# A change to a kernel

A Trainium2 kernel in raw Bass. Each change is traced through the code before it is run; then its result is given, and at the end why.

## The inputs

From the reference program:

~~~python
kernel_name = 'mk_macaron_d1_jaxref_r4_9d4e77'
~~~

The reference program's inputs, by name, type and shape:

~~~text
L0_attn_x: float32 [8, 512, 256]
L0_attn_weight: float32 [4096, 256]
L0_ffn_wqkv: float32 [2, 256, 1536]
L0_ffn_q_scale: float32 [2, 64]
L0_ffn_k_scale: float32 [2, 64]
L0_ffn_wo: float32 [2, 512, 256]
L0_ffn_ln_g: float32 [2, 256]
L0_ffn_ln_b: float32 [2, 256]
L0_ffn_w1: float32 [2, 256, 1364]
L0_ffn_b1: float32 [2, 1364]
L0_ffn_w2: float32 [2, 682, 256]
L0_ffn_b2: float32 [2, 256]
~~~

## The kernel

This version passes the check below. Parts that the changes do not touch are left out, as marked.

~~~python
from contextlib import ExitStack
import numpy as np
import concourse.bass as bass
from concourse import mybir
ALU = mybir.AluOpType
ACT = mybir.ActivationFunctionType
AX = mybir.AxisListType
F32 = mybir.dt.float32
F32R = mybir.dt.float32r
P = 128
B, N, D = 8, 512, 256
NT = N // P
KD = D // P
HEADS, DH = 8, 64
PAIRS = HEADS // 2
INNER = HEADS * DH
HID = int(D * 4 * 2 / 3)
FJ = HID // P
HR = HID - FJ * P
# ... lines 20 to 22 left out
LAYERS = 2
ROUNDS = LAYERS * B
UNITS = HEADS
GH = 16
# ... lines 27 to 30 left out
PE_STEPS = ("S0 -g3 -a2 S1 -w0 -a3 S2 -g4 T0 S3 -w1 T1 S4 -a4 -w2 T2 A0 S5 A1 T3 S6 -w3 T4 S7 A2 A3 +z0 +z1 -w4 "
            "-g5 T5 +q0 +k0 A4 T6 +k1 -w5 +q1 A5 W0 T7 A6 +q2 W1 A7 +Q0 +k2 +K0 W2 W3 B +K1 +k3 +Q1 +q3 +Q2 +v0 "
            "+v1 +v2 n0 n1 +v3 +Q3 g0 a0 +K2 g1 a1 +K3 g2").split()
ACT_STEPS = ("-G2 -G3 E0 -u2 E1 i0 E2 i2 H0 -G4 H1 E3 i1 -u3 H2 E4 O0 H3 E5 -u4 E6 H4 O1 +zh0 +zh1 E7 -G5 +sq0 H5 "
             "-u5 +sk0 H6 +sq1 +sk1 H7 O2 f0 +sq2 O3 f1 +Qc0 +Kc0 +sk2 +sk3 +Qc1 +sq3 +vh0 +vh1 +Qc2 +Kc1 nh0 nh1 "
             "G0 f2 +vh2 +vh3 +Qc3 +Kc2 u0 G1 +Kc3 u1").split()
DVE_STEPS = ("X0 -y2 X1 R0 X2 i0 R1 L0 X3 i2 -y3 R2 L1 -y4 X4 i1 R3 L2 X5 R4 L3 X6 X7 P0 R5 L4 P1 R6 +zl0 +zl1 L5 "
             "-y5 +rq0 R7 +rk0 L6 +ss0 -F -e +rk1 +ss1 +rq1 L7 +c0 P2 f0 P3 f1 +rq2 +c1 +rk2 x +ss2 l +rk3 r +rq3 "
             "j +ss3 nl0 nl1 B +c2 y0 f2 +Y +c3 y1").split()
POOL_STEPS = ("-ul1 N0 -ul2 N1 N2 N3 -ul3 N4 -ul4 N5 N6 -ul5 N7 +d0 +p0 +b0 +p1 +b1 +d1 +b2 +d2 +p2 s +b3 +d3 +p3 "
# ... lines 41 to 46 stand in the diff
    for token in table:
        ahead = (token[0] == "+") - (token[0] == "-")
        if ahead > 0 and not nxt or ahead < 0 and not prev:
            continue
        name = token.lstrip("+-")
        kind = name.rstrip("0123456789")
        yield kind, int(name[len(kind):] or 0), n + ahead
def unit(u):
    pair, half = u // 2, u % 2
# ... lines 56 to 60 left out
def rotary_tables():
    f = np.float32
    half = np.arange(0, DH, 2, dtype=f)
# ... lines 64 to 78 left out
def build(nc, ctx, x, g_w, wqkv, q_scale, k_scale, wo, ln_g, ln_b, w1, b1, w2, b2, tables, out):
    def sb(name, shape, dt=F32, c=ctx):
        return c.enter_context(nc.sbuf_tensor(name, shape, dt))
    def sem(name):
        return ctx.enter_context(nc.semaphore(name))
    def need(eng, s, value):
        if isinstance(value, int) and value <= 0:
            return
        eng.wait_ge(s, value)
# ... lines 88 to 91 left out
    def f32(ap):
        return ap.bitcast(F32)
# ... lines 94 to 106 left out
    ident = sb("ident", [P, P])
# ... lines 108 to 114 left out
    wqkv_s = [sb(f"wqkv_{s}", [P, KD, 3 * INNER], F32R) for s in ("hi", "lo")]
    wo_s = [sb(f"wo_{s}", [P, PAIRS, D], F32R) for s in ("hi", "lo")]
    w1_s = [sb(f"w1_{s}", [P, KD, W1_GROUPS * P], F32R) for s in ("hi", "lo")]
    w2_s = [sb(f"w2_{s}", [P, FJ + 1, D], F32R) for s in ("hi", "lo")]
# ... lines 119 to 122 left out
    gn = sb("gn", [P, NT, D])
    gy0 = [sb(f"gy_{s}", [P, NT, D], F32R) for s in ("hi", "lo")]
    gst = sb("gst", [P, NT, 6])
# ... lines 126 to 131 stand in the diff
        st0 = sb("st0", [P, B * NT, 6], c=first)
        mv0 = sb("mv0", [P, B * NT, 2], c=first)
        ve0 = sb("ve0", [P, B * NT], c=first)
# ... lines 135 to 144 stand in the diff
    m2 = [turned_sin[:, w, :] for w in range(2)]
    squares = sb("squares", [P, 2, INNER], c=ffn_mem)
    sq = [squares[:, w, :] for w in range(2)]
# ... lines 148 to 172 stand in the diff
    flat_w2 = [w_[:].rearrange("p k d -> p (k d)") for w_ in w2_s]
    gy = [[y_[:] for y_ in gy0], [w_[:, 0:NT * D].rearrange("p (t d) -> p t d", d=D) for w_ in flat_w2]]
    goT = [[w_[:, r * KD * N:(r + 1) * KD * N].rearrange("p (c n) -> p c n", n=N) for w_ in flat_w1]
# ... lines 176 to 178 left out
    gaz = [[w_[:, side * N:(side + 1) * N] for side in range(2)] for w_ in flat_wo]
    half_rows = [slice(side * P // 2, (side + 1) * P // 2) for side in range(2)]
    ge = sb("ge", [P, 4, N], c=glb_mem)
# ... lines 182 to 188 stand in the diff
    TB = [psum[:, 2, :], psum[:, 3, :]]
    AV = psum[:, 4, :]
# ... lines 191 to 203 left out
    S = {n: sem(n) for n in names}
    def stage_end(eng, k):
        eng.drain().then_inc(S["stage"], 1)
        eng.wait_ge(S["stage"], 5 * (k + 1))
    block = ctx.enter_context(nc.Block())
# ... lines 209 to 215 stand in the diff
            a_round(n0 + 2 + j)
        a_round(n0 + B - 1, switch=2 * call + 1)
        a_round(n0 + B, load=2 * call + 1, layer=1)
        with eng.Fori(0, B - 2) as j:
            a_round(n0 + B + 1 + j, final=B * (call + 1), layer=1)
# ... lines 221 to 228 stand in the diff
        return wbuf[c % 2][:, 0:G_COLS * D]
    def w_base(stage):
        return stage * (W_A + W_F) + (G_CHUNKS if stage >= 2 else 0)
    G_BASE = 2 * (W_A + W_F)
# ... lines 233 to 235 left out
    def weights_done(eng, k):
        eng.wait_ge(S["w_lo"], k)
    G_STEPS = GH * NT
# ... lines 239 to 252 left out
    LAG_OUT = 5 - (NT - 1)
    LAG_ADD = 11 - (NT - 1)
# ... lines 255 to 261 stand in the diff
        for b in range(B):
            sp.dma_start(x_all[:, b * NT:(b + 1) * NT, :], tokens(x, b)).then_inc(S[f"x0_in{b}"], 16)
        def chunk(k, dst_src):
            if k >= 2:
                sp.wait_ge(S["w_lo"], k - 1)
            for dst, src in dst_src:
                sp.dma_start(dst, src).then_inc(S[f"w_in{k % 2}"], 16)
        def w_qkv(stage):
            l, k = stage % LAYERS, w_base(stage)
            if stage:
                sp.wait_ge(S["dve_rq"], NT * B * stage)
                sp.wait_ge(S["dve_rk"], NT * B * stage)
            sp.dma_start(rope[:], tables).then_inc(S["w_small"], 16)
            for i, ap in enumerate((q_scale, k_scale)):
                sp.dma_start(qks[:, i, :], ap[l:l + 1, :].to_broadcast([P, DH])).then_inc(S["w_small"], 16)
            for kt in range(KD):
                chunk(k + kt, [(w_buf(k + kt), wqkv[l, kt * P:(kt + 1) * P, :])])
# ... lines 279 to 285 left out
        def w_vectors(stage):
# ... lines 287 to 290 left out
            for c in range(2):
                lo = HID * (1 - c)
                sp.dma_start(b1v[:, c, 0:FJ], b1[l, lo:lo + FJ * P].rearrange("(j p) -> p j", p=P)
                             ).then_inc(S["w_small"], 16)
                p0 = P // 2 * (1 - c)
# ... lines 296 to 312 left out
        def x_ahead(m, stored):
            waits = [(S["pe_z"], KD * m)]
            if stored is not None:
                waits.append((S["x_stored"], stored))
            need_apart(sp, *waits)
            sp.dma_start(xnext[:], tokens(stream, m)).then_inc(S["x_in"], 16)
# ... lines 319 to 321 left out
        def shift(m):
# ... lines 323 to 327 left out
            sp.dma_start(nrm[0:1, 1:NT, P:D], xmid[P - 1:P, 0:NT - 1, P:D]).then_inc(S["shift_in"], 16)
        def x_old(m, call):
            need_apart(sp, (S["pe_n"], KD * (m + 1)))
            before_ = x if call == 0 else x_mid[1]
            sp.dma_start(nrm[:], tokens(before_, m - call * ROUNDS - B)).then_inc(S["xold_in"], 16)
        def keep(m, final, call):
            need_apart(sp, (S["dve_w2"], 2 * m + 2))
            if final:
                after = x_mid[0] if call == 0 else out
                sp.dma_start(tokens(after, m - call * ROUNDS - B), xmid[:]).then_inc(S["x_stored"], 16)
            else:
                sp.dma_start(tokens(stream, m + B), xmid[:]).then_inc(S["x_stored"], 16)
# ... lines 340 to 342 left out
        for call in range(2):
            def first(n, call=call):
                x_ahead(n, None)
# ... lines 346 to 378 left out
            if call == 0:
                sp.sem_inc(S["g_out"], 1)
                for c in range(2, G_CHUNKS):
                    w_g(c)
                sp.wait_ge(S["x_stored"], 16 * ROUNDS)
                def store(b, r):
                    need_apart(sp, (S["g_acc"], NT * GH * (b + 1)))
                    sp.dma_start(tokens(x_mid[1], b), gx[r][:]).then_inc(S["g_sum"], 16)
# ... lines 387 to 405 stand in the diff
        nc.gpsimd.memset(mask[:], 0.0)
# ... lines 407 to 419 left out
        for half in range(2):
            cols = slice(half * B * NT // 2, (half + 1) * B * NT // 2)
            pool.wait_ge(S["x0_var"], half + 1)
            nc.gpsimd.tensor_tensor(rs0[:, cols], ve0[:, cols], half0[:, cols], ALU.pow).then_inc(S["x0_rs"], 1)
# ... lines 424 to 431 stand in the diff
                if kind == "d":
                    pool.wait_ge(S["dve_rk"], NT * m + i + 1)
                    nc.gpsimd.tensor_tensor(m1[1][i % 2], m1[1][i % 2], m2[1], ALU.add).then_inc(S["pool_k"], 1)
                if kind == "p":
                    pool.wait_ge(S["dve_ssq"], NT * m + i + 1)
                    need(pool, S["dve_scale"], m)
                    nc.gpsimd.tensor_tensor(rinv[:, i, :], ssq[:, i, :], minus_half[:], ALU.pow
                                            ).then_inc(S["pool_r"], 1)
                if kind == "N":
                    need_apart(pool, (S["dve_rz"], UNITS * m + i + 1))
                    heads, blocks = unit(i)
                    for side, h in enumerate(heads):
                        for b, t in enumerate(blocks):
                            a = P if t == 0 else 0
                            pu = probs[:, i % 3, 2 * side + b, a:]
                            last = nc.gpsimd.tensor_scalar(pu, pu, rz[:, h, t:t + 1], 1.0, ALU.mult, ALU.mult)
                    last.then_inc(S["pool_n"], 1)
                if kind == "s":
                    pool.wait_ge(S["dve_var"], m + 1)
                    nc.gpsimd.tensor_tensor(rs[:], ve[:], minus_half[:, 0:NT], ALU.pow).then_inc(S["pool_rs"], 1)
                if kind == "ul":
                    hr = gate[:, i % 2, :] if i < FJ else hid_r[:]
                    pool.wait_ge(S["act_u"], (FJ + 1) * m + i + 1)
                    nc.gpsimd.tensor_tensor(hid[1][:, i % 2, :], hr, f32(hid[0][:, i % 2, :]), ALU.subtract
                                            ).then_inc(S["pool_u"], 1)
# ... lines 457 to 459 left out
        for call in range(2):
            def first(n):
                some_steps(n - 1, False, True, 1)
# ... lines 463 to 471 left out
            if call == 0:
                def sequence(b, r, which):
                    for k in g_steps(which, TAIL):
                        if k < G_STEPS:
                            pool.wait_ge(S["g_hi"], G_STEPS * b + k + 1)
                            if which != "first" or k >= 4:
                                pool.wait_ge(S["g_o"], KD * (G_STEPS * b + k - 3))
                            nc.gpsimd.tensor_tensor(ges[1][:, k % 4, :], ge[:, k % 4, :], f32(ges[0][:, k % 4, :]),
                                                    ALU.subtract).then_inc(S["g_lo"], 1)
                        if k == NEXT_POW and which != "last":
                            power("g_var", "g_rs", b + 1)
# ... lines 483 to 488 stand in the diff
    def _(act):
        copy = nc.scalar.copy
        def split_hi(k, outs):
            chunk_in(act, k)
            for o, i, scale in outs:
                if scale is None:
                    last = copy(o, i)
                else:
                    last = nc.scalar.activation(o, i, ACT.Copy, scale=scale)
            last.then_inc(S["w_hi"], 1)
        def w_qkv(stage, kt):
            k = w_base(stage)
            for name in ("pe_q", "pe_k", "pe_v"):
                need(act, S[name], NT * B * stage)
            split_hi(k + kt, [(wqkv_s[0][:, kt, :], w_buf(k + kt), None)])
        def w_o(stage):
            k = w_base(stage)
            need(act, S["pe_wo"], PAIRS * B * stage)
            if stage == LAYERS:
                act.wait_ge(S["g_s"], G_STEPS * B)
# ... lines 509 to 522 left out
        def start(stage):
            weights_done(act, w_base(stage) + W_A)
        for kt in range(KD):
# ... lines 526 to 555 stand in the diff
                    heads, blocks = unit(i)
                    for side, h in enumerate(heads):
# ... lines 558 to 563 left out
                if kind == "H":
# ... lines 565 to 567 left out
                    copy(pT[:, i % 2, 0, 0:w], TB[0][:, 0:w]).then_inc(S["act_p"], 1)
                if kind == "O":
                    act.wait_ge(S["pe_av"], UNITS * m + 2 * i + 2)
                    need(act, S["pe_wo"], PAIRS * m + i - 1)
                    copy(oT[0][:, i % 2, :], PAIR[i % 2]).then_inc(S["act_av"], 1)
                if kind == "nh":
# ... lines 574 to 576 left out
                    copy(nT[0][:, i, :], TB[i]).then_inc(S["act_n"], 1)
                if kind == "G":
                    p0, s = (0, P) if i < FJ else (P // 2, HR)
# ... lines 580 to 583 left out
                    b1 = b1t[layer if load is None or m == n else 0]
                    nc.scalar.activation(gate[0:s, i % 2, :], UB[p0:p0 + s, :], ACT.Gelu,
                                         bias=b1[p0:p0 + s, 2 * i:2 * i + 1]).then_inc(S["act_gate"], 1)
                if kind == "u":
# ... lines 588 to 590 left out
                    copy(hid[0][:, i % 2, :], hr).then_inc(S["act_u"], 1)
# ... lines 592 to 603 left out
        def turned(b, pp):
            act.wait_ge(S["g_t"], GH * b + 2 * pp + 1)
            need(act, S["g_s"], G_STEPS * b + 8 * (pp - 1))
            copy(gaz[pp % 2][0][half_rows[0], :], TB[0][half_rows[0], :])
            copy(gaz[pp % 2][1][half_rows[1], :], TB[0][half_rows[1], :]).then_inc(S["g_tc"], 1)
            act.wait_ge(S["g_t"], GH * b + 2 * pp + 2)
            copy(gaT[pp % 2], TB[1]).then_inc(S["g_tc"], 1)
        for call in range(2):
            def first(n):
                some_steps(n - 1, False, True, 1)
            def a_round(n, prev=True, nxt=True, load=None, switch=None, final=0, layer=0):
                some_steps(n, prev, nxt, None, load, switch, layer)
            def last(m, final, call=call):
# ... lines 617 to 621 left out
                    turned(0, 0)
                stage_end(act, 1 + 2 * call)
# ... lines 624 to 630 stand in the diff
                        if k % 8 == 2 and k < G_STEPS:
                            pp = k // 8 + 1
                            if pp < GH // 2:
# ... lines 634 to 636 left out
                        if k < G_STEPS:
                            h, t = k // NT, k % NT
                            act.wait_ge(S["g_s"], G_STEPS * b + k + 1)
                            if which != "first" or k >= 4:
                                act.wait_ge(S["g_lo"], G_STEPS * b + k - 3)
# ... lines 642 to 644 left out
                        if kk is not None and kk % NT == NT - 1:
                            h = kk // NT
                            for half in range(KD):
                                act.wait_ge(S["g_o"], KD * (NT * (GH * c + h) + NT - 1) + half + 1)
                                need(act, S["g_w"], GH * c + h - 1)
                                copy(goT[h % 2][0][:, half, :], psum[:, 4 + half, :]).then_inc(S["g_ohi"], 1)
                        if k == NEXT_HI and which != "last":
                            y_hi(b + 1, 1 - r)
                        if which == "first" and k % 8 == W_G:
                            w_g(k // 8)
# ... lines 655 to 660 stand in the diff
                sequences(act, sequence)
                stage_end(act, 2)
    @block.vector
    def _(dve):
        V = nc.vector
        H0 = B * NT // 2
        for half in range(2):
# ... lines 668 to 671 left out
            dve.wait_ge(S["x0_stats"], H0 * (2 * half + 1))
            for t in range(half * H0, (half + 1) * H0):
                V.bn_aggr(mv0[:, t, :], st0[:, t, :]).then_inc(S["x0_stats"], 1)
            dve.wait_ge(S["x0_stats"], H0 * (2 * half + 2))
# ... lines 676 to 694 left out
        def w_qkv(stage, kt):
            k = w_base(stage)
            split_lo(k + kt, [(wqkv_s[1][:, kt, :], wqkv_s[0][:, kt, :], w_buf(k + kt), None)])
            dve.wait_ge(S["rope_ok"], stage + 1)
# ... lines 699 to 712 left out
        def biases(stage):
            dve.wait_ge(S["bias_mm"], stage + 1)
            b1 = b1t[stage % LAYERS]
            V.tensor_tensor(b1[:, 0:2 * FJ], b1[:, 0:2 * FJ], AV[:, 0:2 * FJ], ALU.add)
            for c, p0 in enumerate((P // 2, 0)):
                col = slice(2 * FJ + c, 2 * FJ + c + 1)
                last = V.tensor_tensor(b1[p0:p0 + HR, col], b1[p0:p0 + HR, col], AV[p0:p0 + HR, col], ALU.add)
# ... lines 720 to 727 stand in the diff
        for w_ in w2_s:
            V.memset(f32(w_[:, FJ, :]), 0.0)
# ... lines 730 to 734 left out
        w_rope(0)
        for kt in range(KD):
# ... lines 737 to 754 stand in the diff
                    h232 = "p (h s d) -> p h s d"
                    sin = rope[:, 2 * w + 1, i].rearrange("p (s d) -> p s d", s=2)
                    V.tensor_tensor(m2[w].rearrange(h232, h=HEADS, s=2), src.rearrange(h232, h=HEADS, s=2)[:, :, ::-1, :],
                                    sin.unsqueeze(1).to_broadcast([P, HEADS, 2, DH // 2]), ALU.mult
                                    ).then_inc(S[("dve_rq", "dve_rk")[w]], 1)
                if kind == "ss":
                    for w in range(2):
                        dve.wait_ge(S[("act_sq", "act_sk")[w]], NT * m + i + 1)
# ... lines 763 to 766 left out
                    V.tensor_scalar(ssq[:, i, :], ssq[:, i, :], 1e-24, None, ALU.max).then_inc(S["dve_ssq"], 1)
# ... lines 768 to 773 left out
                if kind == "Y":
# ... lines 775 to 777 left out
                    V.tensor_scalar(rq[:, 1], rinv[:, :, 0:HEADS], -QK_SCALE, None, ALU.mult).then_inc(S["dve_scale"], 1)
                if kind == "X":
                    heads, blocks = unit(i)
                    for side, h in enumerate(heads):
                        waits = [(S["pe_s"], 2 * (UNITS * m + i) + side + 1)]
# ... lines 783 to 797 left out
                if kind == "R":
# ... lines 799 to 801 left out
                    V.reciprocal(rz[:, hs, ts], zs[:, hs, ts]).then_inc(S["dve_rz"], 1)
                if kind == "L":
# ... lines 804 to 806 left out
                    V.tensor_copy(pT[:, i % 2, 1, 0:w], TB[1][:, 0:w]).then_inc(S["dve_p"], 1)
                if kind == "P":
                    dve.wait_ge(S["act_av"], PAIRS * m + i + 1)
# ... lines 810 to 847 left out
                if kind == "y":
# ... lines 849 to 854 left out
                    b1 = b1t[layer if load is None or m == n else 0]
# ... lines 856 to 899 left out
        def normalise(b, dst, src, s_rs, done):
# ... lines 901 to 904 left out
            last.then_inc(S[done], 1)
        def y_lo(b, r):
            dve.wait_ge(S["g_yhi"], b + 1)
            V.tensor_tensor(gy[r][1].rearrange("p t d -> p (t d)"), gn[:].rearrange("p t d -> p (t d)"),
                            f32(gy[r][0].rearrange("p t d -> p (t d)")), ALU.subtract).then_inc(S["g_ylo"], 1)
# ... lines 910 to 918 left out
        for call in range(2):
            def first(n):
                some_steps(n - 1, False, True, 1)
            def a_round(n, prev=True, nxt=True, load=None, switch=None, final=0, layer=0):
                some_steps(n, prev, nxt, None, load, switch, final, layer)
            def last(m, final, call=call):
# ... lines 925 to 939 left out
                if call == 0:
                    dve.wait_ge(S["pe_p"], 2 * UNITS * ROUNDS)
                    pack(0, 0, 0)
                some_steps(m + 1, True, False, -1, final=final, layer=1, part=slice(4, None))
                stage_end(dve, 1 + 2 * call)
# ... lines 945 to 951 stand in the diff
                        if k < G_STEPS:
                            dve.wait_ge(S["g_exp"], G_STEPS * b + k + 1)
                            if which != "first" or k >= 4:
                                dve.wait_ge(S["g_o"], KD * (G_STEPS * b + k - 3))
# ... lines 956 to 963 left out
                        if kk is not None and kk % NT == NT - 1:
                            h = kk // NT
                            V.reciprocal(grz[:, h, :], gz[:, h, :]).then_inc(S["g_rz"], 1)
                            for half in range(KD):
                                dve.wait_ge(S["g_ohi"], KD * (GH * c + h) + half + 1)
                                V.tensor_tensor(goT[h % 2][1][:, half, :], psum[:, 4 + half, :],
                                                f32(goT[h % 2][0][:, half, :]), ALU.subtract).then_inc(S["g_olo"], 1)
                        c, q, kk = back(b, r, which, k, LAG_ADD)
                        if kk is not None and kk % NT == NT - 1:
                            h = kk // NT
                            dve.wait_ge(S["g_w"], GH * c + h + 1)
                            dve.wait_ge(S["g_rz"], GH * c + h + 1)
# ... lines 976 to 981 left out
                        if kk == G_STEPS - 1:
                            dve.wait_ge(S["g_acc"], NT * GH * (c + 1))
# ... lines 984 to 988 left out
                        if kk == G_STEPS - 1:
                            dve.wait_ge(S["g_out"], 16 * c + 1)
                            normalise(c, gout, gx[q], "g_rs2", "g_z")
                        if which != "last":
                            if k == NEXT_ST:
                                dve.wait_ge(S["g_in"], 16 * (b + 2))
                                statistics(b + 1, gx[1 - r], "g_st", "g_mv")
# ... lines 996 to 1001 stand in the diff
                        if which == "first" and k % 8 == W_G:
                            w_g(k // 8)
                        if which == "last" and k == W_NEXT:
# ... lines 1005 to 1010 stand in the diff
                stage_end(dve, 2)
    def banks_of(kind, i):
        if kind in "qkv":
# ... lines 1014 to 1016 left out
        if kind in "Ww":
# ... lines 1018 to 1020 left out
    def bank_before(bank, kind, i, first_n, last_n, n=None):
# ... lines 1022 to 1024 left out
        at = [(k, j) for k, j, _ in line].index((kind, i))
        for back in range(1, 3 * len(line)):
            turns, place = divmod(at - back, len(line))
            k, j, ahead = line[place]
            behind = ahead + turns - line[at][2]
# ... lines 1030 to 1033 left out
    def _(pe):
        mm, turn = nc.tensor.matmul, nc.tensor.transpose
        stage_end(pe, 0)
        def three(out_, lhs, rhs, start, stop, **kw):
            mm(out_, lhs[0], rhs[0], start=start, stop=False, **kw)
            mm(out_, lhs[1], rhs[0], start=False, stop=False, **kw)
            return mm(out_, lhs[0], rhs[1], start=False, stop=stop, **kw)
        def start(stage):
            weights_done(pe, w_base(stage) + W_A)
        def bank_free(bank, kind, i, m, call):
            n0 = call * ROUNDS
            found = bank_before(bank, kind, i, n0, n0 + ROUNDS - 1, m if isinstance(m, int) else None)
# ... lines 1046 to 1052 stand in the diff
                need(pe, S["dve_rq"], NT * c + j + 1)
            if k == "k":
                need(pe, S["dve_rk"], NT * c + j + 1)
            if k == "v":
                need(pe, S["act_v"], NT * c + j + 1)
            if k == "Q":
                need(pe, S["act_qt"], NT * c + j + 1)
            if k == "K":
                need(pe, S["act_kt"], NT * c + j + 1)
            if k == "S":
                need(pe, S["dve_s"], 2 * (UNITS * c + j) + side + 1)
            if k == "T":
                need(pe, S[("act_p", "dve_p")[side]], UNITS * c + j + 1)
            if k == "n":
                need(pe, S["dve_nlo"], KD * c + j + 1)
            if k == "A":
                need(pe, S["dve_av"], PAIRS * c + j // 2 + 1)
            if k == "a" or k == "g" and j == FJ:
                need(pe, S["dve_hid"], (FJ + 1) * c + j + 1)
            if k == "g" and j < FJ:
                need(pe, S["act_gate"], (FJ + 1) * c + j + 1)
            if k == "W":
                need(pe, S["dve_wo"], 2 * c + 2)
            if k == "w":
                need(pe, S["dve_w2"], 2 * c + 2)
        def biases(stage):
# ... lines 1079 to 1082 left out
            pe.wait_ge(S["dve_av"], PAIRS * B * stage + 3)
            for j in range(FJ + 1):
                s = P if j < FJ else HR
                for c in range(2):
                    lo = HID * (1 - c) + j * P
                    p0 = P // 2 * (1 - c) if j == FJ else 0
                    for kt in range(KD):
# ... lines 1090 to 1104 stand in the diff
                    if fresh_qkv is not None:
                        weights_done(pe, w_base(fresh_qkv) + KD)
                        fresh_qkv = None
# ... lines 1108 to 1114 stand in the diff
                if kind in "QK":
                    w = "QK".index(kind)
                    if w == 0:
                        pe.wait_ge(S["pool_q"], NT * m + i + 1)
# ... lines 1119 to 1125 stand in the diff
                    if i == 0:
                        pe.wait_ge(S["act_qt"], NT * (m + 1))
# ... lines 1128 to 1145 left out
                if kind == "A":
                    heads, blocks = unit(i)
                    p, cols = i // 2, turned_columns(blocks[0])
                    if i == 0:
                        pe.wait_ge(S["act_v"], NT * (m + 1))
                    pe.wait_ge(S["act_p"], UNITS * m + i + 1)
                    pe.wait_ge(S["dve_p"], UNITS * m + i + 1)
                    for j in sorted({j for j, _ in cols}):
                        at = [k for k, (j_, _) in enumerate(cols) if j_ == j]
# ... lines 1155 to 1161 left out
                if kind == "W":
# ... lines 1163 to 1165 left out
                    pe.wait_ge(S["dve_av"], PAIRS * m + i + 1)
# ... lines 1167 to 1176 left out
                if kind in "ga":
# ... lines 1178 to 1184 left out
                    for kt in range(KD):
                        lo = (i if c else FJ + i) * P
# ... lines 1187 to 1203 left out
        def turn_pair(b, pp):
            pe.wait_ge(S["g_pack"], 4 * b + pp // 2 + 1)
# ... lines 1206 to 1212 left out
        for call in range(2):
            def first(n, call=call):
                some_steps(n - 1, False, True, call, 1)
# ... lines 1216 to 1219 left out
            def last(m, final, call=call):
                some_steps(m + 1, True, False, call, -1, table=PE_DRAIN, part=slice(0, -1))
                if call == 0:
                    turn_pair(0, 0)
                some_steps(m + 1, True, False, call, -1, table=PE_DRAIN, part=slice(-1, None))
# ... lines 1225 to 1234 stand in the diff
                                turn_pair(b + 1, 0)
                        if k < G_STEPS:
                            h, t = k // NT, k % NT
                            if k % 8 == 0:
                                pe.wait_ge(S["g_tc"], GH * b + 2 * (h // 2) + 2)
                            if which != "first" or k >= 2:
                                pe.wait_ge(S["g_exp"], G_STEPS * b + k - 1)
# ... lines 1242 to 1244 left out
                        if kk is not None:
                            h, t = kk // NT, kk % NT
                            pe.wait_ge(S["g_lo"], G_STEPS * c + kk + 1)
# ... lines 1248 to 1253 left out
                        if kk is not None and kk % NT == NT - 1:
# ... lines 1255 to 1258 left out
                            for half in range(KD):
                                pe.wait_ge(S["g_olo"], KD * (GH * c + h) + half + 1)
# ... lines 1261 to 1269 stand in the diff
INPUTS = ["L0_attn_x", "L0_attn_weight", "L0_ffn_wqkv", "L0_ffn_q_scale", "L0_ffn_k_scale", "L0_ffn_wo",
          "L0_ffn_ln_g", "L0_ffn_ln_b", "L0_ffn_w1", "L0_ffn_b1", "L0_ffn_w2", "L0_ffn_b2"]
# ... lines 1272 to 1279 left out
        args.append(nc.dram_tensor(name, a.shape, mybir.dt.from_np(a.dtype), kind="ExternalInput").ap())
# ... lines 1281 to 1286 left out
~~~

## The check

Each version is built for the chip and then run in the instruction-level simulator with its race detector on. The run must end, and the outputs must be finite and agree with the reference within bounds. A version can fail by a data race, a semaphore race, a deadlock, NaN or inf, wrong values, a read of memory that it has not written, or a refusal by the build. The simulator fills memory that was never written with NaN and refuses most reads of bytes that still belong to an earlier tile.

## Change 1, to the kernel above

~~~diff
--- before.py
+++ after.py
@@ -41,6 +41,18 @@
               "ul0").split()
 PE_DRAIN = "-g3 -a2 -w0 -a3 -g4 -w1 -a4 -g5 -w2 -w3 -w4 -w5".split()
 ACT_DRAIN = "-G2 -G3 -u2 -G4 -u3 -G5 -u4 -u5".split()
+AHEAD_PE = {22: "+z0 +z1", 27: "+q0", 28: "+k0", 29: "+q1", 30: "+k1", 35: "+Q0", 36: "+q2", 37: "+K0", 38: "+k2",
+            43: "+Q1", 44: "+q3", 45: "+K1", 46: "+k3", 51: "+v0", 52: "+Q2", 53: "+v1", 54: "+K2", 55: "+v2",
+            56: "+Q3", 57: "+v3", 58: "+K3"}
+AHEAD_ACT = {23: "+zh0 +zh1", 28: "+sq0", 29: "+sk0", 30: "+sq1", 31: "+sk1", 36: "+Qc0", 37: "+sq2", 38: "+Kc0",
+             39: "+sk2", 44: "+Qc1", 45: "+sq3", 46: "+Kc1", 47: "+sk3", 52: "+vh0", 53: "+Qc2", 54: "+vh1",
+             55: "+Kc2", 56: "+vh2", 57: "+Qc3", 58: "+vh3", 59: "+Kc3"}
+AHEAD_DVE = {23: "+zl0", 24: "+zl1", 28: "+rq0", 29: "+rk0", 30: "+ss0", 31: "+rq1", 32: "+rk1", 33: "+ss1",
+             34: "+c0", 36: "+c1", 37: "+rq2", 39: "+rk2", 40: "+ss2", 45: "+rq3", 47: "+rk3", 48: "+ss3",
+             49: "+c2", 53: "+c3", 54: "+Y"}
+AHEAD_POOL = {29: "+b0", 30: "+d0", 31: "+p0", 32: "+b1", 33: "+d1", 34: "+p1", 38: "+b2", 40: "+d2", 41: "+p2",
+              46: "+b3", 48: "+d3", 49: "+p3"}
+AHEAD_ORDER = " ".join(AHEAD_PE.values()).replace("+", "").split()
 def steps(table, n, prev, nxt, only=None, part=slice(None)):
     if only is not None:
         table = [token for token in table if (token[0] == "+") - (token[0] == "-") == only][part]
@@ -126,6 +138,17 @@
     gmv = sb("gmv", [P, NT, 2])
     gve = sb("gve", [P, NT])
     grs = sb("grs", [P, NT])
+    ssq = sb("ssq", [P, NT, 2 * HEADS])
+    rinv = sb("rinv", [P, NT, 2 * HEADS])
+    rq = sb("rq", [P, 2, NT, HEADS])
+    mx = sb("mx", [P, HEADS, NT])
+    nb = sb("nb", [P, HEADS, NT])
+    zs = sb("zs", [P, HEADS, NT])
+    rz = sb("rz", [P, HEADS, NT])
+    st = sb("st", [P, NT, 2, 6])
+    mv = sb("mv", [P, NT, 2])
+    ve = sb("ve", [P, NT])
+    rs = sb("rs", [P, NT])
     ffn_mem = ExitStack()
     with ExitStack() as first:
         x_all = sb("x_all", [P, B * NT, D], c=first)
@@ -135,10 +158,7 @@
         rs0 = sb("rs0", [P, B * NT], c=first)
         half0 = sb("half0", [P, B * NT], c=first)
     xnext = sb("xnext", [P, NT, D], c=ffn_mem)
-    xmid = sb("xmid", [P, NT, D], c=ffn_mem)
-    nrm = sb("nrm", [P, NT, D], c=ffn_mem)
     hT = [sb(f"hT_{s}", [P, KD, N], F32R, ffn_mem) for s in ("hi", "lo")]
-    nT = [sb(f"nT_{s}", [P, KD, N], F32R, ffn_mem) for s in ("hi", "lo")]
     turned_qk = sb("turned_qk", [P, 2, 2, INNER], c=ffn_mem)
     m1 = [[turned_qk[:, w, r, :] for r in range(2)] for w in range(2)]
     turned_sin = sb("turned_sin", [P, 2, INNER], c=ffn_mem)
@@ -148,25 +168,20 @@
     qT = sb("qT", [P, PAIRS, N], c=ffn_mem)
     kT = sb("kT", [P, PAIRS, N], c=ffn_mem)
     vs = sb("vs", [P, NT, INNER], c=ffn_mem)
+    xmid = sb("xmid", [P, NT, D], c=ffn_mem)
+    nrm = sb("nrm", [P, NT, D], c=ffn_mem)
+    nT = [sb(f"nT_{s}", [P, KD, N], F32R, ffn_mem) for s in ("hi", "lo")]
     pT = sb("pT", [P, 2, 2, 4 * P], c=ffn_mem)
     oT = [sb(f"oT_{s}", [P, 2, N], F32R, ffn_mem) for s in ("hi", "lo")]
     gate = sb("gate", [P, 2, N], c=ffn_mem)
     hid_r = sb("hid_r", [P, N], c=ffn_mem)
     hid = [sb(f"hid_{s}", [P, 2, N], F32R, ffn_mem) for s in ("hi", "lo")]
-    ssq = sb("ssq", [P, NT, 2 * HEADS], c=ffn_mem)
-    rinv = sb("rinv", [P, NT, 2 * HEADS], c=ffn_mem)
-    rq = sb("rq", [P, 2, NT, HEADS], c=ffn_mem)
-    mx = sb("mx", [P, HEADS, NT], c=ffn_mem)
-    nb = sb("nb", [P, HEADS, NT], c=ffn_mem)
-    zs = sb("zs", [P, HEADS, NT], c=ffn_mem)
-    rz = sb("rz", [P, HEADS, NT], c=ffn_mem)
-    st = sb("st", [P, NT, 2, 6], c=ffn_mem)
-    mv = sb("mv", [P, NT, 2], c=ffn_mem)
-    ve = sb("ve", [P, NT], c=ffn_mem)
-    rs = sb("rs", [P, NT], c=ffn_mem)
     ffn_mem.close()
+    G_CHUNKS = 8
+    G_COLS = GH * KD // G_CHUNKS
     glb_mem = ExitStack()
-    gw = [sb(f"gw_{s}", [P, GH * KD, D], F32R, glb_mem) for s in ("hi", "lo")]
+    sb("ahead", [P, 3, NT, D], c=glb_mem)
+    gw_ = sb("gw", [P, G_CHUNKS, 2, G_COLS, D], F32R, glb_mem)
     gaT_ = [sb(f"gaT{r}", [P, N], F32R, glb_mem) for r in range(2)]
     flat_wo = [w_[:].rearrange("p k d -> p (k d)") for w_ in wo_s]
     flat_w1 = [w_[:].rearrange("p k d -> p (k d)") for w_ in w1_s]
@@ -182,7 +197,7 @@
     ges = [sb(f"ge_{s}", [P, 4, N], F32R, glb_mem) for s in ("hi", "lo")]
     gz = sb("gz", [P, GH, NT], c=glb_mem)
     grz = sb("grz", [P, GH, NT], c=glb_mem)
-    gout = sb("gout", [P, NT, D], c=glb_mem)
+    gout = gn
     glb_mem.close()
     psum = ctx.enter_context(nc.psum_tensor("psum", [P, 8, N], F32))
     RB = [psum[:, 0, :], psum[:, 1, :]]
@@ -209,7 +224,8 @@
     def rounds(eng, call, start, a_round, first, last):
         n0 = call * ROUNDS
         start(2 * call)
-        first(n0)
+        if call == 0:
+            first(n0)
         a_round(n0, prev=False, load=2 * call)
         a_round(n0 + 1)
         with eng.Fori(0, B - 3) as j:
@@ -221,8 +237,8 @@
         a_round(n0 + ROUNDS - 1, nxt=False, final=B * (call + 1), layer=1)
         last(n0 + ROUNDS - 1, B * (call + 1))
     W_A, W_F = 3, 3
-    G_CHUNKS = 8
-    G_COLS = GH * KD // G_CHUNKS
+    def gw(side, c):
+        return gw_[:, c // G_COLS, side, c % G_COLS, :]
     def w_buf(k):
         return wbuf[k % 2][:]
     def g_buf(c):
@@ -255,7 +271,9 @@
     LAG_END = LAG_ADD + 1
     TAIL = LAG_END + 4
     NEXT_ST, NEXT_VAR, NEXT_POW, NEXT_N, NEXT_HI, NEXT_LO = 24, 26, 26, 28, 30, 32
-    W_G, W_NEXT, W_NEXT_O = 3, 40, G_STEPS
+    W_G, W_NEXT, W_NEXT_O = 3, 10, G_STEPS
+    def ahead_home(kind, i):
+        return TB[AHEAD_ORDER.index(f"{kind}{i}") % 2]
     END_ST, END_VAR, END_POW, END_N = LAG_END, LAG_END + 1, LAG_END + 1, LAG_END + 3
     @block.sync
     def _(sp):
@@ -387,19 +405,21 @@
                     need_apart(sp, (S["g_z"], b + 1))
                     sp.dma_start(tokens(stream, b + ROUNDS), gout[:]).then_inc(S["g_out"], 16)
                 def sequence(b, r, which):
+                    if which == "last":
+                        x_ahead(ROUNDS, None)
+                        w_qkv(2)
                     if which != "first":
                         store(b - 1, 1 - r)
                         if which != "last":
                             need_apart(sp, (S["g_sum"], 16 * b))
                             sp.dma_start(gx[1 - r][:], tokens(x_mid[0], b + 1)).then_inc(S["g_in"], 16)
                         else:
-                            w_qkv(2)
                             w_o(2)
                 sequences(sp, sequence)
                 store(B - 1, 1)
+                stage_end(sp, 2)
                 sp.wait_ge(S["g_sum"], 16 * B)
                 sp.wait_ge(S["g_out"], 16 * B + 1)
-                stage_end(sp, 2)
     @block.gpsimd
     def _(pool):
         nc.gpsimd.memset(ident[:], 0.0)
@@ -424,8 +444,8 @@
         stage_end(pool, 0)
         def start(stage):
             pass
-        def some_steps(n, prev, nxt, only=None, part=slice(None)):
-            for kind, i, m in steps(POOL_STEPS, n, prev, nxt, only, part):
+        def some_steps(n, prev, nxt, only=None, part=slice(None), table=POOL_STEPS):
+            for kind, i, m in steps(table, n, prev, nxt, only, part):
                 if kind == "b":
                     pool.wait_ge(S["dve_rq"], NT * m + i + 1)
                     nc.gpsimd.tensor_tensor(m1[0][i % 2], m1[0][i % 2], m2[0], ALU.add).then_inc(S["pool_q"], 1)
@@ -483,6 +503,8 @@
                         c, _, kk = back(b, r, which, k, END_POW)
                         if kk == G_STEPS - 1:
                             power("g_var2", "g_rs2", c)
+                        if which == "last" and k in AHEAD_POOL:
+                            some_steps(ROUNDS - 1, False, True, table=AHEAD_POOL[k].split())
                 sequences(pool, sequence)
                 stage_end(pool, 2)
     @block.scalar
@@ -526,30 +548,34 @@
             w_qkv(0, kt)
         w_o(0)
         stage_end(act, 0)
-        def some_steps(n, prev, nxt, only=None, load=None, switch=None, layer=0, table=ACT_STEPS, part=slice(None)):
+        def home(kind, i):
+            return {"z": RB[i % 2], "q": RB[3 * i % 2], "k": RB[(3 * i + 1) % 2], "v": RB[(3 * i + 2) % 2],
+                    "Q": TB[0], "K": TB[1]}[kind]
+        def some_steps(n, prev, nxt, only=None, load=None, switch=None, layer=0, table=ACT_STEPS, part=slice(None),
+                       home=home):
             for kind, i, m in steps(table, n, prev, nxt, only, part):
                 if kind == "zh":
                     for name in ("pe_q", "pe_k", "pe_v"):
                         need(act, S[name], NT * m)
                     act.wait_ge(S["pe_z"], KD * m + i + 1)
                     if i == 0:
-                        copy(hT[0][:, 0, :], RB[0]).then_inc(S["act_z"], 1)
+                        copy(hT[0][:, 0, :], home("z", 0)).then_inc(S["act_z"], 1)
                     else:
-                        copy(hT[0][:, 1, 1:N], RB[1][:, 0:N - 1]).then_inc(S["act_z"], 1)
+                        copy(hT[0][:, 1, 1:N], home("z", 1)[:, 0:N - 1]).then_inc(S["act_z"], 1)
                 if kind in ("sq", "sk"):
                     w = ("sq", "sk").index(kind)
                     act.wait_ge(S[("pe_q", "pe_k")[w]], NT * m + i + 1)
                     need(act, S["dve_ssq"], NT * m + i)
-                    nc.scalar.activation(sq[w], RB[(3 * i + w) % 2], ACT.Square).then_inc(S[("act_sq", "act_sk")[w]], 1)
+                    nc.scalar.activation(sq[w], home("qk"[w], i), ACT.Square).then_inc(S[("act_sq", "act_sk")[w]], 1)
                 if kind == "vh":
                     act.wait_ge(S["pe_v"], NT * m + i + 1)
                     need(act, S["pe_av"], UNITS * m)
-                    copy(vs[:, i, :], RB[(3 * i + 2) % 2]).then_inc(S["act_v"], 1)
+                    copy(vs[:, i, :], home("v", i)).then_inc(S["act_v"], 1)
                 if kind in ("Qc", "Kc"):
                     w = ("Qc", "Kc").index(kind)
                     act.wait_ge(S[("pe_qt", "pe_kt")[w]], NT * m + i + 1)
                     need(act, S["pe_s"], 2 * UNITS * m)
-                    copy((qT, kT)[w][:, :, i * P:(i + 1) * P], TB[w].rearrange("p (a q) -> p a q", a=PAIRS)
+                    copy((qT, kT)[w][:, :, i * P:(i + 1) * P], home("QK"[w], i).rearrange("p (a q) -> p a q", a=PAIRS)
                          ).then_inc(S[("act_qt", "act_kt")[w]], 1)
                 if kind == "E":
                     act.wait_ge(S["dve_nb"], UNITS * m + i + 1)
@@ -624,7 +650,7 @@
             rounds(act, call, start, a_round, first, last)
             if call == 0:
                 def w_g(c):
-                    split_hi(G_BASE + c, [(gw[0][:, c * G_COLS:(c + 1) * G_COLS, :].rearrange("p k d -> p (k d)"),
+                    split_hi(G_BASE + c, [(gw_[:, c, 0].rearrange("p k d -> p (k d)"),
                                            g_buf(c), None)])
                 def sequence(b, r, which):
                     for k in g_steps(which, TAIL):
@@ -655,6 +681,9 @@
                         if which == "last" and k == W_NEXT:
                             for kt in range(KD):
                                 w_qkv(2, kt)
+                        if which == "last" and k in AHEAD_ACT:
+                            need(act, S["g_w"], GH * b + (4 if k < 35 else 8 if k < 51 else 10))
+                            some_steps(ROUNDS - 1, False, True, table=AHEAD_ACT[k].split(), home=ahead_home)
                         if which == "last" and k == W_NEXT_O:
                             w_o(2)
                 act.wait_ge(S["x_stored"], 16 * ROUNDS)
@@ -720,8 +749,9 @@
             last.then_inc(S["bias_ok"], 1)
             dve.wait_ge(S["bias_ok"], stage + 1)
         def start(stage):
-            V.memset(f32(hT[0][:, 1, 0:1]), 0.0)
-            V.memset(f32(hT[1][:, 1, 0:1]), 0.0)
+            if stage == 0:
+                V.memset(f32(hT[0][:, 1, 0:1]), 0.0)
+                V.memset(f32(hT[1][:, 1, 0:1]), 0.0)
             V.tensor_copy(hid_r[:], ones_r[:].to_broadcast([P, N]))
         for w_ in w1_s:
             V.memset(f32(w_[:, :, 2 * FJ * P:]), 0.0)
@@ -737,18 +767,21 @@
             w_qkv(0, kt)
         w_o(0)
         stage_end(dve, 0)
-        def some_steps(n, prev, nxt, only=None, load=None, switch=None, final=0, layer=0, part=slice(None)):
-            for kind, i, m in steps(DVE_STEPS, n, prev, nxt, only, part):
+        def home(kind, i):
+            return {"z": RB[i % 2], "q": RB[3 * i % 2], "k": RB[(3 * i + 1) % 2]}[kind]
+        def some_steps(n, prev, nxt, only=None, load=None, switch=None, final=0, layer=0, part=slice(None),
+                       table=DVE_STEPS, home=home):
+            for kind, i, m in steps(table, n, prev, nxt, only, part):
                 if kind == "zl":
                     dve.wait_ge(S["act_z"], KD * m + i + 1)
-                    V.tensor_tensor(hT[1][:, i, i:N], RB[i][:, 0:N - i], f32(hT[0][:, i, i:N]), ALU.subtract
+                    V.tensor_tensor(hT[1][:, i, i:N], home("z", i)[:, 0:N - i], f32(hT[0][:, i, i:N]), ALU.subtract
                                     ).then_inc(S["dve_z"], 1)
                 if kind in ("rq", "rk"):
                     w = ("rq", "rk").index(kind)
                     dve.wait_ge(S[("act_sq", "act_sk")[w]], NT * m + i + 1)
                     need(dve, S[("pe_qt", "pe_kt")[w]], NT * m + i - 1)
                     need(dve, S[("pool_q", "pool_k")[w]], NT * m + i)
-                    src = RB[(3 * i + w) % 2]
+                    src = home("qk"[w], i)
                     h64 = "p (h d) -> p h d"
                     V.tensor_tensor(m1[w][i % 2].rearrange(h64, h=HEADS), src.rearrange(h64, h=HEADS),
                                     rope[:, 2 * w, i].unsqueeze(1).to_broadcast([P, HEADS, DH]), ALU.mult)
@@ -945,7 +978,7 @@
             rounds(dve, call, start, a_round, first, last)
             if call == 0:
                 def w_g(c):
-                    g2 = [g[:, c * G_COLS:(c + 1) * G_COLS, :].rearrange("p k d -> p (k d)") for g in gw]
+                    g2 = [gw_[:, c, side].rearrange("p k d -> p (k d)") for side in range(2)]
                     split_lo(G_BASE + c, [(g2[1], g2[0], g_buf(c), None)])
                 def sequence(b, r, which):
                     for k in g_steps(which, TAIL):
@@ -996,6 +1029,7 @@
                             if k == NEXT_VAR:
                                 variance(b + 1, "g_mv", "g_var")
                             if k == NEXT_N:
+                                dve.wait_ge(S["g_out"], 16 * b + 1)
                                 normalise(b + 1, gn, gx[1 - r], "g_rs", "g_y")
                             if k == NEXT_LO:
                                 y_lo(b + 1, 1 - r)
@@ -1005,6 +1039,9 @@
                             w_rope(2)
                             for kt in range(KD):
                                 w_qkv(2, kt)
+                        if which == "last" and k in AHEAD_DVE:
+                            need(dve, S["g_w"], GH * b + 4)
+                            some_steps(ROUNDS - 1, False, True, table=AHEAD_DVE[k].split(), home=ahead_home)
                         if which == "last" and k == W_NEXT_O:
                             w_o(2)
                 sequences(dve, sequence)
@@ -1046,7 +1083,8 @@
             if found is None:
                 return
             k, j, behind = found
-            c, side = m + behind, int(bank[-1] == "1")
+            read(k, j, m + behind, int(bank[-1] == "1"))
+        def read(k, j, c, side):
             if k == "z":
                 need(pe, S["dve_z"], KD * c + j + 1)
             if k == "q":
@@ -1090,15 +1128,20 @@
                         last = mm(AV[p0:p0 + s, 2 * j + c:2 * j + c + 1], w_buf(k + kt)[:, lo:lo + s],
                                   lnp[stage % LAYERS][:, 1, kt:kt + 1], start=kt == 0, stop=kt == KD - 1, skip_group_check=True)
             last.then_inc(S["bias_mm"], 1)
-        def some_steps(n, prev, nxt, call, only=None, load=None, switch=None, table=PE_STEPS, part=slice(None)):
+        def home(kind, i):
+            return {"z": RB[i % 2], "q": RB[3 * i % 2], "k": RB[(3 * i + 1) % 2], "v": RB[(3 * i + 2) % 2],
+                    "Q": TB[0], "K": TB[1]}[kind]
+        def some_steps(n, prev, nxt, call, only=None, load=None, switch=None, table=PE_STEPS, part=slice(None),
+                       home=home, ahead=False):
             fresh_qkv, fresh_wo, fresh_w1, fresh_w2 = switch, load if load and load % LAYERS else None, load, load
             for kind, i, m in steps(table, n, prev, nxt, only, part):
                 for bank in banks_of(kind, i):
-                    bank_free(bank, kind, i, m, call)
+                    if not ahead:
+                        bank_free(bank, kind, i, m, call)
                 if kind == "z":
                     pe.wait_ge(S["x_in"], 16 * (m + 1))
                     for t in range(NT):
-                        last = turn(RB[i][:, t * P:(t + 1) * P], xnext[:, t, i * P:(i + 1) * P], ident[:])
+                        last = turn(home("z", i)[:, t * P:(t + 1) * P], xnext[:, t, i * P:(i + 1) * P], ident[:])
                     last.then_inc(S["pe_z"], 1)
                 if kind in "qkv":
                     w = "qkv".index(kind)
@@ -1108,7 +1151,7 @@
                     if i == 0:
                         pe.wait_ge(S["dve_z"], KD * (m + 1))
                     for kt in range(KD):
-                        last = three(RB[(3 * i + w) % 2], [h[:, kt, i * P:(i + 1) * P] for h in hT],
+                        last = three(home(kind, i), [h[:, kt, i * P:(i + 1) * P] for h in hT],
                                      [x_[:, kt, w * INNER:(w + 1) * INNER] for x_ in wqkv_s],
                                      kt == 0, kt == KD - 1)
                     last.then_inc(S[("pe_q", "pe_k", "pe_v")[w]], 1)
@@ -1119,7 +1162,7 @@
                     else:
                         pe.wait_ge(S["dve_k"], NT * m + i + 1)
                     for a in range(PAIRS):
-                        last = turn(TB[w][:, a * P:(a + 1) * P], m1[w][i % 2][:, a * P:(a + 1) * P], ident[:])
+                        last = turn(home(kind, i)[:, a * P:(a + 1) * P], m1[w][i % 2][:, a * P:(a + 1) * P], ident[:])
                     last.then_inc(S[("pe_qt", "pe_kt")[w]], 1)
                 if kind == "S":
                     heads, blocks = unit(i)
@@ -1225,10 +1268,23 @@
                 stage_end(pe, 1 + 2 * call)
             rounds(pe, call, start, a_round, first, last)
             if call == 0:
+                def ahead(b, k):
+                    pe.wait_ge(S["g_tc"], GH * b + 2 * min((k - 1) // 8 + 2, GH // 2))
+                    if k == 27:
+                        weights_done(pe, w_base(2) + KD)
+                    for token in AHEAD_PE[k].split():
+                        at = AHEAD_ORDER.index(token[1:])
+                        if at >= 2:
+                            read(AHEAD_ORDER[at - 2][0], int(AHEAD_ORDER[at - 2][1:]), ROUNDS, 0)
+                        some_steps(ROUNDS - 1, False, True, 1, table=[token], home=ahead_home, ahead=True)
                 def sequence(b, r, which):
                     for k in g_steps(which, TAIL):
                         if k % 8 == 1 and k < G_STEPS:
                             pp = k // 8 + 1
+                            if which == "last":
+                                done = " ".join(AHEAD_PE[j] for j in AHEAD_PE if j < k).replace("+", "").split()
+                                for name in done[-2:]:
+                                    read(name[0], int(name[1:]), ROUNDS, 0)
                             if pp < GH // 2:
                                 turn_pair(b, pp)
                             elif which != "last":
@@ -1261,9 +1317,11 @@
                                 for t in range(NT):
                                     last = three(ACC[t // 2][:, (t % 2) * D:(t % 2 + 1) * D],
                                                  [o[:, half, t * P:(t + 1) * P] for o in goT[h % 2]],
-                                                 [g[:, h * KD + half, :] for g in gw],
+                                                 [gw(side, h * KD + half) for side in range(2)],
                                                  t % 2 == 0 and half == 0, half == KD - 1, skip_group_check=True)
                             last.then_inc(S["g_w"], 1)
+                        if which == "last" and k in AHEAD_PE:
+                            ahead(b, k)
                 pe.wait_ge(S["g_zero"], 1)
                 sequences(pe, sequence)
                 stage_end(pe, 2)
~~~

### Trace

1. The hunks, in order.
 - Tables: adds `AHEAD_PE/ACT/DVE/POOL` (step number to tokens) and `AHEAD_ORDER`.
 - Memory: moves `ssq`…`rs` to outer memory; reorders `xmid`, `nrm`, `nT`; adds the pad `ahead`; `gw_` becomes chunk-major; `gout = gn`.
 - `rounds`: `first(n0)` runs only for call 0.
 - Helper `gw(side, c)`; `W_NEXT` goes from 40 to 10; `ahead_home` gives TB banks (PSUM 2, 3).
 - SP: `x_ahead(ROUNDS, None)` and `w_qkv(2)` go to the head of the last sequence; `stage_end(sp, 2)` goes ahead of the `g_sum`/`g_out` waits.
 - Pool, ACT, DVE, PE: `some_steps` takes `table` (and `home`); each engine runs its ahead tokens at the end of step k.
 - DVE: new wait on `g_out` before `normalise(b + 1, gn, …)`; the hT memsets run only for stage 0.
 - PE: `read` split out of `bank_free`; new `ahead(b, k)`; new reads before `turn_pair` in the last sequence.

2. Overlay of ffn_mem and glb_mem. Both start at the same base. `ahead` is 3·4·256·4 = 12288 B, which equals xnext 4096 + hT 2·4096. `gw_` chunk c is 2·4·256·4 = 8192 B, holding heads 2c and 2c+1. After hT come turned_qk (8192 B, chunk 0), turned_sin + squares (8192 B, chunk 1), qT (chunk 2), kT (chunk 3), vs (chunk 4). So m1, m2 and sq need heads 0 to 3 finished; qT and kT need heads 0 to 7; vs needs heads 0 to 9. DVE has `need(dve, S["g_w"], GH * b + 4)`, and ACT has `4 if k < 35 else 8 if k < 51 else 10`. sq0 is at 28, Qc0 at 36, vh0 at 52: every threshold matches its buffer. Pool's in-place adds follow `dve_rq`/`dve_rk`.

3. Does `x_ahead(ROUNDS, None)` read DRAM that store(0) may still be writing? It waits only for `pe_z`. But SP issued store(5) one sequence earlier, after `g_z` 6, and DVE's normalise for c = 5 waited for `g_out` ≥ 16·5+1 = 81. The stores are one at a time through that chain, so store(0) has landed. xnext is under the pad, and `pe_z` ≥ KD·16 covers its earlier readers.

4. `gout = gn`: in sequence b, gout for c = b−1 is written at k = 11 (END_N = 8+1+3 = 12, kk = 63). Its store must finish before gn is written at k = 28; `dve.wait_ge(S["g_out"], 16 * b + 1)` counts exactly stores 0 to b−1. The ACT read of gn at 30 is followed by DVE's `g_yhi` wait at 32, before the next k = 11 write.

5. SP's early `stage_end`: the final store reads gn and DRAM while others enter call 1. SP keeps both waits before it issues its own call-1 DMAs, and gn is no longer in the overlay. The place where gx is declared is left out.

6. `W_NEXT` = 10: w_base(2) = 2·6+8 = 20. SP's chunks 20 and 21 wait `w_lo` ≥ 19 and 20, met by the first-sequence g chunks. They are issued before store(6), so DVE's k = 10 does not wait for its own k = 11. PE's `weights_done(pe, w_base(2) + KD)` at k = 27 wants 22, given at DVE k = 10.

7. TB sharing with `turn_pair`. At k = 22 PE waits `g_tc` for min(21//8+2, 8) = 4 pairs, that is pp 0 to 3, and pp = 3 was issued at k = 17. So TB is empty before z0 and z1. ahead() then waits for the reader of the token two places back, which shares the bank by parity.

8. The reverse direction: before each `k % 8 == 1` step of the last sequence PE runs `for name in done[-2:]: read(...)`. Could such a read wait for something that PE itself has yet to enable? Tokens come from `AHEAD_PE[j]` with j < k.
 - k = 25: z0, z1 → `dve_z`, given by DVE at 23 and 24.
 - k = 33: q1, k1 → `dve_rq`/`dve_rk`, DVE at 31 and 32.
 - k = 41: K0, k2 → ACT at 38, DVE at 39.
 - k = 49: K1, k3 → ACT at 46, DVE at 47.
 - k = 57: entries up to 56 end with 55 "+v2", 56 "+Q3", so the pair is v2, Q3 → ACT at 56 and ACT at 57.
 The first four are produced at an earlier step number; the fifth one is at the same step number.

9. Is k = 57 reached by that code? The guard is `if k % 8 == 1 and k < G_STEPS`: 57 % 8 = 1 and 57 < 64. `pp` = 8, so no `turn_pair` follows, but the `if which == "last"` reads stand before the `pp < GH // 2` test and run anyway. read("Q", 3, 16, 0) emits `need(pe, S["act_qt"], NT * c + j + 1)` = 4·16+3+1 = 68. Call 0 gives 64; Qc0 to Qc2 at ACT 36, 44 and 52 give 67. Only Qc3 gives 68.

10. What ACT needs before Qc3. `AHEAD_ACT` has 57: "+Qc3", and that block stands near the end of the step body. Earlier in the same k = 57 body is `act.wait_ge(S["g_s"], G_STEPS * b + k + 1)`, which is 64·7+58 = 506. Could PE have supplied 506 already? PE's score block for index k comes after the reads within step k, with `h, t = k // NT, k % NT` and the throttle `g_exp ≥ G_STEPS * b + k - 1`. The increment line itself is left out, but w_o's `g_s ≥ G_STEPS * B` and `turned`'s `G_STEPS * b + 8 * (pp - 1)` fix one per step. After PE's step 56 the count is 64·7+57 = 505.

11. So PE at the top of 57 holds for act_qt 68; ACT holds for g_s 506 before Qc3; PE gives 506 only after passing that read. Each engine takes its stream in order, so neither is overtaken. DVE's k = 57 wait on `g_exp` then stalls too, and the others follow. This holds for any timing.

12. Remaining places: `ahead` on PE skips `bank_free` but has its own `read`; operands of the moved transposes and copies stay PE to PSUM and PSUM to SBUF, legal for TensorE and ScalarE by the Trainium skill's PSUM page. Pool's ahead tokens touch SBUF only. hT column 0 stays zeroed under the pad, since zh/zl for i = 1 write from column 1. No earlier race shows in the printed lines.

13. Weighing: the overlay, the gn alias and the DRAM read all close. The circular wait at k = 57 of the last sequence does not depend on schedule, and nothing found comes before it. The forecast is a hang in the global stage.

Verdict before the run: it deadlocks (chance of passing: 5 in 100).

### Result

The version deadlocked.

~~~text
DeadlockException: Deadlock detected!
simulate(): machine quiescent with 5 timeline(s) still parked — deadlock:
  Core 0: ACT waits for PE, PE waits for ACT.
  The program has branches, so an instruction said to be still to come may never run.
  Core 0: ACT is stuck at I-7253 (EventSemaphore, just before kernel.py:668): g_s (Sem188) is 505 and must be >= 506. PE I-26115 (Matmult, kernel.py:1298) would add 1, but comes 1 instruction after I-26114, where PE is stuck; 6 more instructions would add to it.
  Core 0: PE is stuck at I-26114 (EventSemaphore, just before kernel.py:1298): act_qt (Sem139) is 67 and must be >= 68. ACT I-7264 (TensorCopy, kernel.py:578) would add 1, but comes 7 instructions after I-7253, where ACT is stuck; 24 more instructions would add to it.
  Core 0: SP is stuck at I-441 (EventSemaphore, just before kernel.py:404): g_acc (Sem197) is 496 and must be >= 512. DVE I-14231 (TensorScalarPtr, kernel.py:1011) would add 1, but comes 10 instructions after I-14215, where DVE is stuck; 15 more instructions would add to it.
  Core 0: DVE is stuck at I-14215 (EventSemaphore, just before kernel.py:989): g_exp (Sem189) is 505 and must be >= 506. ACT I-7254 (Activation, kernel.py:668) would add 1, but comes 1 instruction after I-7253, where ACT is stuck; 6 more instructions would add to it.
  Core 0: PL is stuck at I-2793 (EventSemaphore, just before kernel.py:499): g_hi (Sem190) is 505 and must be >= 506. DVE I-14216 (TensorCopy, kernel.py:989) would add 1, but comes 1 instruction after I-14215, where DVE is stuck; 6 more instructions would add to it.
~~~

## Trying a fix

Steps 9 to 11 found it: PE's `done[-2:]` read at k = 57 wants `act_qt` 68 (67 present), while ACT wants `g_s` 506 (505 present). With `pp` 8 no `turn_pair` follows, so those reads should run only where `pp < GH // 2`.

~~~diff
--- before.py
+++ after.py
@@ -1282,5 +1282,5 @@
                         if k % 8 == 1 and k < G_STEPS:
                             pp = k // 8 + 1
-                            if which == "last":
+                            if which == "last" and pp < GH // 2:
                                 done = " ".join(AHEAD_PE[j] for j in AHEAD_PE if j < k).replace("+", "").split()
                                 for name in done[-2:]:
~~~

PE can now issue score 57 and bring `g_s` to 506, so ACT reaches Qc3. TB stays guarded: v3 waits for v2's copy and K3 for Q3's, in `ahead`. Reads before real `turn_pair` calls remain. The risk is what the hang hid: the skipped `first(n0)` of call 1, the first bank waits there, and SP's final store after its early `stage_end`, where left-out lines place `gx`. Chance of passing: 77 in 100.

The patched version passed the check.

The run confirms that the guard ends the hang and that no second fault stood behind it in the simulator; the patched version was not run on a chip. The patch cures the fault. It gives up no overlap and no part of the change. At k = 25, 33, 41 and 49 a `turn_pair` follows and the reads stay, so no other place needs mending. The forecast leaves the place of `gx` open, since its declaration is left out.

## Why change 1 failed

A wait placed in an engine's in-order stream must not ask for a count whose producer first needs something that the same engine issues later. The rule comes from how semaphores and the five instruction streams work, so a chip would hang too (not run); the Trainium skill's page on debugging hangs names unsatisfiable semaphore waits as a usual cause. Before the change PE had no such read in the global sequences, and call 1's `first(n0)` came only after the stage barrier.

The trace in hindsight. The forecast was right. Steps 8 to 11 decided it. They hold except for one number in step 9: `AHEAD_ACT` has `+Qc2` at 53, not at 52, which still comes before 57, so the count of 67 stands. Step 5 is wrong in three places: the final store reads `gx` and `gn` in SBUF and writes DRAM, and does not read DRAM; it is `gout` that left the overlay, since `gn` was already in outer memory, and `x_ahead(ROUNDS, None)`, `w_qkv(2)` and `w_o(2)` are issued before the two waits, so only SP's remaining call-1 DMAs follow them. Step 10 placed the score block after the reads and inferred one `g_s` per step with the increment line left out; the message, with PE's next instruction adding the missing 1, bears that out. The patched version, which differs from the failing one only in this guard, passed with the overlay, the `gn` alias and the early DRAM load of steps 2 to 7 in place, which supports those steps for the simulator; the chip is not settled by it.

To carry over. When one engine's work is hand-interleaved into a step table, compare, for each added wait, the producer's step number and its place within the step with what the producer must first receive from the waiter. Test the guard on the loop's last trip, where the action being protected may no longer happen.
